# A change to a kernel

A Trainium2 kernel in raw Bass. Each change is traced through the code before it is run; then its result is given, and at the end why.

## The inputs

From the reference program:

~~~python
kernel_name = 'mk_prb_d1_jaxref_r4_2dd148'
~~~

The reference program's inputs, by name, type and shape:

~~~text
L0_attn_x: float32 [4, 1024, 256]
L0_attn_Wq: float32 [256, 256]
L0_attn_bq: float32 [256]
L0_attn_Wk: float32 [256, 256]
L0_attn_bk: float32 [256]
L0_attn_Wv: float32 [256, 256]
L0_attn_bv: float32 [256]
L0_attn_Wo: float32 [256, 256]
L0_attn_bo: float32 [256]
L0_ffn_router_w: float32 [16, 256]
L0_ffn_router_b: float32 [16]
L0_ffn_w1: float32 [1024, 256]
L0_ffn_b1: float32 [1024]
L0_ffn_w2: float32 [256, 1024]
L0_ffn_b2: float32 [256]
~~~

## The kernel

This version passes the check below. Parts that the changes do not touch are left out, as marked.

~~~python
from contextlib import ExitStack
import numpy as np
import concourse.bass as bass
from concourse import mybir
F32 = mybir.dt.float32
BF16 = mybir.dt.bfloat16
I32 = mybir.dt.int32
ALU = mybir.AluOpType
ACT = mybir.ActivationFunctionType
AX = mybir.AxisListType
P = 128
B, T, D = 4, 1024, 256
H, HD = 16, 16
F, NBLK, TOPK = 1024, 16, 4
NT = T // P
KB = D // P
FB = F // P
GH = 4
NG = H // GH
GROUPS = B * NG
HALF = 512
QTR = 256
VW = HD + 1
OW = 32
NTERM = 6
NPIECE = 3
KROWS = NTERM * HD
SROWS = KROWS + NPIECE
Q_PIECE = (0, 1, 2, 0, 1, 0)
K_PIECE = (0, 0, 0, 1, 1, 2)
BIG = 1e30
LOWEST = -3e38
EPS = 1e-5
SCALE = 1.0 / float(HD) ** 0.5
RSQRT_MAGIC = float(0x5F3759DF)
NEWTON = 3
LN_CHAIN = 3 + 3 * NEWTON
LN_STEPS = 2 * NT + LN_CHAIN
FIRST_STEPS = 2 * NT + 2 * (1 + 3)
WARM = 15
UNITS = [(c, j) for c in range(2) for j in range(NT) if j * P < (c + 1) * HALF]
NU = len(UNITS)
MAXU = [(3, 0, 512), (2, 0, 384), (1, 0, 256), (0, 0, 128), (4, 0, 512), (5, 0, 512), (6, 0, 512), (7, 0, 512),
        (7, 1, 512), (6, 1, 384), (5, 1, 256), (4, 1, 128)]
HALF_OF = [i // 4 for i, c, w in MAXU]
BANKS, P_COLS, STACKS = 7, 2304, 3
MOST = 4
RUNS = ((0, 1, 2, 3), (4, 5, 6, 7), (8, 9, 10, 11))
AHEAD = NU * GH + 8
SPARE = 4000
STACK_INC = 16 * 2
Y_INC = 16 * 2
PIECES_INC = 16 * 2 * NTERM
def chain(b, r):
    return b * 4 + r - 1
def diagonal(c, j):
    return j * P >= c * HALF
def hid(b, q, *blocks):
    return [("hid", b, q, m) for m in blocks]
def ffn(b, *tiles):
    return [("ffn", b, t, part) for t in tiles for part in range(2)]
def proj(b, *halves):
    return [("proj", b, r, c) for r, c in halves]
def xnT_of(b, *pairs):
    return [("xnT", b, u) for u in pairs]
def values_of(b, *tiles):
    return [("v", b, t) for t in tiles]
def out_of(b, *pairs):
    return [("out", b, u) for u in pairs]
COST = {"hid": 2 * 4 * QTR, "masked": 2 * 4 * QTR + QTR, "ffn": FB // 2 * 4 * D, "proj": KB * 4 * HALF, "v": KB * 4 * (D + NBLK),
        "xnT": 4 * 2 * P, "chosenT": NT * P, "out": 4 * 4 * D, "outl": 3 * 4 * D, "maxT": P, "bo": KB * 4 * D}
ON_S = ("xnT", "proj", "v", "hid")
FIRST = (xnT_of(0, 0, 1) + proj(0, (0, 0), (1, 0)) + xnT_of(0, 2, 3) + proj(0, (0, 1), (1, 1))
         + values_of(0, *range(NT)) + proj(0, (2, 0), (2, 1), (3, 0), (3, 1)) + [("bo",), ("chosenT", 0)]
         + hid(0, 0, *range(FB)))
def cost(what):
    return COST["masked" if what[:2] == ("hid", 0) else what[0]]
def after(k, works):
    return [(k, what) for what in works]
def group_work(b, g):
# ... lines 81 to 111 left out
            w += after(4, proj(b + 1, (3, 0))) + after(5, proj(b + 1, (3, 1)))
        if b:
            w += after(6, hid(b, 2, 2, 3, 4, 5, 6, 7) + ffn(b, 4, 5))
        else:
            w += after(7, ffn(b, 6))
    else:
        if more:
            w += after(0, values_of(b + 1, *range(NT)))
        if b:
            w += after(0, hid(b, 3, *range(FB)) + ffn(b, 6, 7))
            if not more:
                w += after(9, out_of(b, 0, 1))
        else:
            w += after(6, ffn(b, 7))
    return w
def width(k):
    c, j = UNITS[k]
    return (c + 1) * HALF - max(c * HALF, j * P)
def shared(k):
    return HALF // width(k)
def masked_late(n, k):
    return diagonal(*UNITS[k]) and (False)
def regions():
    owner, at, over = [-4 * NU] * (P_COLS // P), [], []
    for u in range(-3 * NU, GROUPS * NU):
        w = width(u % NU) // P
        first = min(range(len(owner) - w + 1), key=lambda i: (max(owner[i:i + w]), sum(owner[i:i + w])))
        if u >= 0:
            at.append(first * P)
            over.append(max(owner[first:first + w]))
        owner[first:first + w] = [u] * w
    return at, over
PROBS_AT, PROBS_OVER = regions()
READ = {"ffn": 810, "maxT": 500, "chosenT": 1500, "out": 1450, "outl": 800, "bo": 900,
        "hid": 830, "xnT": 1140, "proj": 1380, "v": 830}
CHORE = {"norm": 4900, "turn": 2900, "route": 3000, "found": 6000, "stats": 800, "variance": 1800, "guess": 1000,
         "newton": 1450}
LATE, FREED, HANDED = 460, 370, 420
SPLIT, PLACE = 1200, 16000
GATED, GATES = 500, 20000
POOL = {"gate": 2700, "split": 3600, "sin": 5640, "cos": 5640, "add": 5640, "high": 2500, "rest": 5100, "mid": 2500,
        "low": 5100, "xn": 1580, "bias": 5700}
CHAIN = ("sin", "cos", "add", "high", "rest", "mid", "low")
RELOAD = 60000
NORMALISED = {0: 1, 3: 2, 7: 3}
def arrange():
    order, bank, before = [], {}, {}
    clock, free, user, reader = 0, [0] * BANKS, [None] * BANKS, [None] * BANKS
    ready = {"scalar": 0, "vector": 0}
    maxima = [("max", n, j) for n in range(GROUPS) for j in range(NU * GH)]
    scored, maxed, summed, exps, begun = 0, 0, 0, {}, False
    placed, chores = {}, []
    to_turn = [(n, half) for n in range(GROUPS) for half in range(2)]
# ... lines 165 to 167 left out
    def pool_work(ready, *works):
        pool_todo.extend((ready, what) for what in works)
# ... lines 170 to 183 left out
    def engine_of(kind):
        return "scalar" if kind in ON_S or kind == "score" else "vector"
    def may_fill(kind):
        engine = engine_of(kind)
        held = sum(reader[i] == engine and free[i] > clock for i in range(BANKS))
        return min(free) <= clock and held < MOST
    def fill(what, columns):
        nonlocal clock
        at = min(range(BANKS), key=lambda i: free[i])
        clock = max(clock, free[at]) + columns
        if user[at] is not None:
            before[what] = user[at]
        bank[what], user[at], reader[at] = at, what, engine_of(what[0])
        return at
    def read(what, at, columns):
        engine = engine_of(what[0])
        ready[engine] = max(ready[engine], clock + LATE) + columns
        free[at] = ready[engine] + FREED
    def do_max():
        nonlocal maxed, wide
        what = maxima[maxed]
        i, c, w = MAXU[what[2] // GH]
        order.append(what)
        wide = w > P
        maxed += 1
        read(what, fill(what, w), 5 * w // 2 + (160 if i > 3 and c == 0 else 310))
        n, k = (maxed - 1) // (NU * GH), (maxed - 1) % (NU * GH) + 1
        if k in (4 * GH, NU * GH):
            pool_work(ready["vector"], ("split", n, 0 if k == 4 * GH else 1))
    def do_score(n, k, h):
        nonlocal scored, wide
        what = ("score", n, k, h)
# ... lines 216 to 225 left out
    def run_end():
        at = summed % NU
        return summed + sum(len(run) for run in RUNS if at in run)
    def do_norm():
        chore = next(chore for chore in chores if chore[2][0] == "norm")
        chores.remove(chore)
        chores.insert(0, (0, 0, chore[2]))
        do_chore()
    def do_run():
        nonlocal summed, clock
        stop = run_end()
        while any(what[0] == "norm" for _, _, what in chores):
            do_norm()
        clock = max(clock, exps[stop * GH], values_free if summed % NU in (0, 4) else 0) + 500
        for u in range(summed, stop):
            order.append(("pv", u))
            clock += 4 * width(u % NU)
        summed = stop
        if stop % NU in (0, 4):
            chores.append((clock, scored + 8, ("norm", (stop - 1) // NU, 0 if stop % NU else 1)))
    def work_ready(what):
        return what[0] != "ffn" or what[1] == 0 or gated.get((what[1], what[2] // 2, 2 * what[3] + 1), clock + 1) <= clock
    def do_work(works):
        nonlocal clock, wide
        what = works.pop(0)
# ... lines 251 to 282 left out
    def chore_ready():
        able = [chore for chore in chores if chore[0] <= clock]
        return able and (ready["vector"] <= clock or any(due <= scored for _, due, _ in able))
# ... lines 286 to 294 left out
        what = chore[2]
# ... lines 296 to 304 left out
    def turn_ready():
        return bool(to_turn) and split.get(to_turn[0], clock + 1) <= clock
    def do_turn():
        work = to_turn.pop(0)
        do_work([("maxT",) + work])
        placed[work] = ready["vector"] + PLACE
    def max_ready():
        return maxed < len(maxima) and maxed < scored + AHEAD and may_fill("max")
    def wide_max_ready():
        return max_ready() and MAXU[maxima[maxed][2] // GH][2] > P
    def score_ready(n, k):
        if k in (0, 4) and placed.get((n, k // 4), clock + 1) > clock:
            return False
        return may_fill("score")
# ... lines 319 to 334 left out
    for n in range(GROUPS):
# ... lines 336 to 341 left out
        for i in range(NU * GH):
# ... lines 343 to 347 left out
            while True:
# ... lines 349 to 360 left out
                elif may_work and done + cost(works[0]) / 2 <= share - SPARE:
                    if not wide and wide_max_ready():
                        do_max()
                    done += do_work(works)
# ... lines 365 to 372 left out
                    clock += 50
        while works:
            do_work(works)
    for what in LAST:
        if what == "run":
            do_run()
        elif what == "norm":
            do_norm()
        else:
            do_work([what])
    pool.extend(what for _, what in pool_todo)
    return order, bank, before, pool
LAST = ["run", "norm"] + [("outl", t) for t in range(NT // 2, NT)]
ORDER, BANK, BEFORE, POOL_ORDER = arrange()
SPLITS = {what[1:]: i for i, what in enumerate(what for what in POOL_ORDER if what[0] == "split")}
STEPS = ORDER[len(FIRST):]
S_ORDER = [what for what in ORDER if what[0] in ON_S + ("score",)]
M_ORDER = [what if what[0] == "score" else what[:3] for what in ORDER
           if what[0] in READ and what[0] not in ON_S and (what[0] != "ffn" or what[3] == 1) or what[0] == "max"
           or what[0] == "score" and masked_late(*what[1:3])]
S_COUNT = {what: n + 1 for n, what in enumerate(S_ORDER)}
M_COUNT = {what: n + 1 for n, what in enumerate(M_ORDER)}
def block_kernel(nc, x, wqT, bq, wkT, bk, wvT, bv, woT, bo, rwT, rb, w1T, b1, w2T, b2,
                 cos_c, sin_c, ident_c, identb_c, tri_c, late_tri_c, sel_c, wo_last_c, term_scratch, max_scratch, y_scratch, gate_scratch, out):
    with ExitStack() as ctx:
        def sb(name, shape, dt=F32):
            return ctx.enter_context(nc.sbuf_tensor(name, shape, dt))
        def sem(name):
            return ctx.enter_context(nc.semaphore(name))
        banks = ctx.enter_context(nc.psum_tensor("banks", [P, BANKS, HALF], F32))
        o_bank = ctx.enter_context(nc.psum_tensor("o_bank", [P, HALF], F32))
        x_sb = sb("x_sb", [P, NT, D])
        xnT = sb("xnT", [P, 2, KB, T])
        acc = sb("acc", [P, NT, D])
        wq_sb = sb("wq_sb", [P, KB, D])
        wk_sb = sb("wk_sb", [P, KB, D])
        wv_sb = sb("wv_sb", [P, KB, D + NBLK])
        wo_sb = sb("wo_sb", [P, KB, D])
        w1_sb = sb("w1_sb", [P, KB, F])
        w2_sb = sb("w2_sb", [P, FB, D])
        bqk_sb = sb("bqk_sb", [P, 2, KB])
        bv_sb = sb("bv_sb", [P, KB])
        rb_sb = sb("rb_sb", [P, NBLK])
# ... lines 416 to 423 left out
        late_tri = sb("late_tri", [P, P], BF16)
        gates = sb("gates", [P, 2, FB, QTR], BF16)
        pieces = sb("pieces", [P, 2, NPIECE, T], BF16)
        q_st = sb("q_st", [P, STACKS, GH, T], BF16)
        k_st = sb("k_st", [P, STACKS, GH, T], BF16)
        v_sb = sb("v_sb", [P, 2, NT, H, VW])
        probs = sb("probs", [P, GH, P_COLS])
        hT = sb("hT", [P, FB, QTR])
        rope_sb = sb("rope_sb", [P, 2, 2, T])
        yT = rope_sb[:, 0]
# ... lines 434 to 475 left out
        s_fill = sem("s_fill")
        s_out = sem("s_out")
        m_fill = sem("m_fill")
# ... lines 479 to 509 left out
        def rope_pair(r):
            return rope_sb[:, r % 2, 0, :], rope_sb[:, r % 2, 1, :]
        block = ctx.enter_context(nc.Block())
        @block.sync
        def _(sp):
# ... lines 515 to 539 left out
            def term_rows(b, r, t):
                return term_scratch[b % 2, r, :, :, t].rearrange("c d n -> (c d) n")
            def load_acc(b, h):
                if b:
                    sp.wait_ge(stored[h], b * 16)
                t = slice(h * NT // 2, (h + 1) * NT // 2)
                sp.dma_start(acc[:, t, :], x_rows[b][:, t, :]).then_inc(acc_in[h], 16)
            def load_x(b):
                sp.wait_ge(s_out, S_COUNT["xnT", b - 1, NT // 2 - 1])
                sp.dma_start(x_sb[:], x_rows[b]).then_inc(x_in, 16)
            def store_out(b, h):
                sp.wait_ge(m_out, M_COUNT["out", b, 2 * h + 1])
                t = slice(h * NT // 2, (h + 1) * NT // 2)
                sp.dma_start(out_rows[b, :, t, :], acc[:, t, :]).then_inc(stored[h], 16)
            def store_first_pieces(r):
                for piece, done in enumerate((first_high, first_mid, first_low)):
                    sp.wait_ge(done, 2 * r + 2)
                    for t in range(NTERM):
                        if (Q_PIECE, K_PIECE)[r][t] == piece:
                            sp.dma_start(term_rows(0, r, t)[0:GH * HD], pieces[0:GH * HD, r, piece, :]).then_inc(
                                first_out[r], 16)
            def store_other_pieces(r):
                for t in range(NTERM):
                    piece = (Q_PIECE, K_PIECE)[r][t]
                    sp.dma_start(term_rows(0, r, t)[GH * HD:P], pieces[GH * HD:P, r, piece, :]).then_inc(
                        pieces_out[0], 16)
            def load_first_stack():
                for qk, stack in enumerate((q_st, k_st)):
                    sp.wait_ge(first_out[qk], NTERM * 16)
                    heads = term_scratch[0, qk, 0:GH]
                    sp.dma_start(stack[0:KROWS, 0], heads.rearrange("c d t n -> (d t) c n")).then_inc(stacked[0], 16)
            def store_pieces(b, r):
                for piece, done in enumerate((high_done, mid_done, low_done)):
                    sp.wait_ge(done, chain(b, r))
                    for t in range(NTERM):
                        if (Q_PIECE, K_PIECE)[r % 2][t] == piece:
                            sp.dma_start(term_rows(b, r, t), pieces[:, r % 2, piece, :]).then_inc(
                                pieces_out[r // 2], 16)
            def load_stacks(n):
                if n >= GROUPS:
                    return
                b, g = n // NG, n % NG
                mb, at = g // 2, n % STACKS
                sp.wait_ge(pieces_out[mb], (b + 1) * PIECES_INC)
                if n >= STACKS:
                    sp.wait_ge(s_out, S_COUNT["score", n - STACKS, NU - 1, GH - shared(NU - 1)])
                for qk, stack in enumerate((q_st, k_st)):
                    heads = term_scratch[b % 2, 2 * mb + qk, (g % 2) * GH:(g % 2 + 1) * GH]
                    sp.dma_start(stack[0:KROWS, at], heads.rearrange("c d t n -> (d t) c n")).then_inc(stacked[at], 16)
            def place_maxima(n, half):
                if n >= GROUPS:
                    return
                sp.wait_ge(m_out, M_COUNT["maxT", n, half])
                if n:
                    sp.wait_ge(max_rows[half], n * 16)
                sp.dma_start(max_scratch[half], max_pcT[:, half, :]).then_inc(max_out[half], 16)
                sp.wait_ge(max_out[half], (n + 1) * 16)
                sp.dma_start(q_st[KROWS:SROWS, n % STACKS, :, half * HALF:(half + 1) * HALF],
                             max_scratch[half].rearrange("(k c i) m -> k c (i m)", k=NPIECE, c=GH)).then_inc(
                                 max_rows[half], 16)
            def store_chosen(b):
                if b >= 3:
                    for buffer in range(2):
                        sp.wait_ge(gates_in[buffer], (b - 2) * 2 * 32)
                sp.wait_ge(m_out, M_COUNT["chosenT", b])
                sp.dma_start(gate_scratch[b % 2], chosenT[:]).then_inc(chosen_out, 16)
            def load_gates(b, q):
                if b == 1 and q == 1:
                    sp.wait_ge(s_out, S_COUNT["hid", 0, 3, FB - 1])
                elif b > 1 or q > 1:
                    sp.wait_ge(gated, (b * 4 + q - 5) * FB // 2)
                if q == 0:
                    sp.wait_ge(chosen_out, b * 16)
                tokens = slice(q * QTR, (q + 1) * QTR)
                for i in range(2):
                    rows = gate_scratch[b % 2].rearrange("(m i) t -> i m t", i=2)[i, :, tokens]
                    sp.dma_start(gates[i * 64:(i + 1) * 64, q % 2], rows.partition_broadcast(64)).then_inc(
                        gates_in[q % 2], 16)
            def store_y(n, c):
                b = n // NG
                if b >= 2 and n % NG == 0:
                    sp.wait_ge(y_in[c], (b - 1) * Y_INC)
                sp.wait_ge(normed, 2 * n + c + 1)
                sp.dma_start(y_scratch[b % 2, n % NG, :, c * HALF:(c + 1) * HALF], o_norm[:, c, :]).then_inc(y_out[c], 16)
            def load_y(b, c, first, stop):
                sp.wait_ge(y_out[c], (b * NG + stop) * 16)
                sp.wait_ge(low_done, chain(min(b + 1, B - 1), 2))
                if b:
                    sp.wait_ge(m_fill, M_COUNT["out", b - 1, 3])
                at = first % 2 * GH * HD
                values = y_scratch[b % 2, first:stop, :, c * HALF:(c + 1) * HALF]
                values = values.rearrange("g (h v) q -> (g h) v q", h=GH)[:, 0:HD, :]
                sp.dma_start(yT[at:at + (stop - first) * GH * HD, first // 2, c * HALF:(c + 1) * HALF],
                             values).then_inc(y_in[c], 16)
# ... lines 634 to 644 left out
            for b in range(B):
# ... lines 646 to 666 left out
                elif not more:
                    sp.wait_ge(s_out, S_COUNT["xnT", B - 1, NT // 2 - 1])
                    sp.dma_start(wo_last, wo_last_c).then_inc(wo_last_in, 16)
                place_maxima(n + 1, 1)
# ... lines 671 to 704 left out
            for u in range(2, 4):
                sp.wait_ge(m_out, M_COUNT["outl", 2 * u + 1])
                t = slice(2 * u, 2 * u + 2)
                sp.dma_start(out_rows[B - 1, :, t, :], acc[:, t, :]).then_inc(stored[1], 16)
# ... lines 709 to 711 left out
        def _(pool):
            def rotate(step, b, r):
                y, y2 = rope_pair(r)
                if step == "sin":
                    pool.wait_ge(turned, chain(b, r))
                    nc.gpsimd.tensor_tensor(y2, y2, sin_sb[:], ALU.mult).then_inc(rotated, 1)
                elif step == "cos":
                    nc.gpsimd.tensor_tensor(y, y, cos_sb[:], ALU.mult).then_inc(rotated, 1)
                else:
                    pool.wait_ge(rotated, chain(b, r) * 2)
                    nc.gpsimd.tensor_tensor(y, y, y2, ALU.add).then_inc(roped, 1)
# ... lines 723 to 743 left out
            def gate(b, q, pair):
                pool.wait_ge(s_out, S_COUNT["hid", b, q, 2 * pair + 1])
                if pair == 0:
                    pool.wait_ge(gates_in[q % 2], (b * 2 + q // 2 - 1) * 32)
                blocks = slice(2 * pair, 2 * pair + 2)
                nc.gpsimd.tensor_tensor(hT[:, blocks, :], hT[:, blocks, :], gates[:, q % 2, blocks, :],
                                        ALU.mult).then_inc(gated, 1)
            def normalise_x(b, t):
                if t == 0:
                    pool.wait_ge(ln_step, FIRST_STEPS + b * LN_STEPS)
                nc.gpsimd.tensor_scalar(x_sb[:, t, :], x_sb[:, t, :], mv[:, t, 0:1], rstd[:, t:t + 1],
                                        ALU.subtract, ALU.mult).then_inc(xn_ready, 1)
            def split_maxima(n, half):
                if n == 0 and half == 0:
                    pool.wait_ge(pad_set, 7)
                pool.wait_ge(m_out, M_COUNT["max", n, (NU if half else 4) * GH - 1])
                if n:
                    pool.wait_ge(m_out, M_COUNT["maxT", n - 1, half])
                top = row_max[:, n % 2, half].rearrange("p h i -> p (h i)")
                done = 4 * SPLITS[n, half]
# ... lines 764 to 773 left out
            def add_biases(b, h):
                t = slice(h * NT // 2, (h + 1) * NT // 2)
                pool.wait_ge(acc_in[h], b * 16 + 16)
                nc.gpsimd.tensor_tensor(acc[:, t, :], acc[:, t, :], bo_sb[:, None, :].broadcast_to([P, NT // 2, D]),
                                        ALU.add).then_inc(acc_ready[h], 1)
# ... lines 779 to 790 left out
            pool.wait_ge(chosen_ready, 1)
            pool.wait_ge(m_out, M_COUNT["bo",])
            nc.gpsimd.tensor_tensor(bo_sb[:], bo_sb[:], b2_sb, ALU.add).then_inc(ones_set, 1)
            pool.wait_ge(ones_set, 3)
            add_biases(0, 0)
            add_biases(0, 1)
            pool.wait_ge(rope_in, 32)
            for r in (2, 3):
                for step in CHAIN[0:3]:
                    rotate(step, 0, r)
            for what in POOL_ORDER:
                if what[0] == "gate":
                    gate(*what[1:])
                elif what[0] == "split":
                    split_maxima(*what[1:])
                elif what[0] == "xn":
                    normalise_x(*what[1:])
                elif what[0] == "bias":
                    add_biases(*what[1:])
                elif what[0] in CHAIN[0:3]:
                    rotate(*what)
                else:
                    split(*what)
        @block.scalar
        def _(act):
            def filled(*what):
                act.wait_ge(s_fill, S_COUNT[what])
                return banks[:, BANK[what], :]
            def first_high_piece(r, c):
                half = slice(c * HALF, (c + 1) * HALF)
                y, _ = rope_pair(r)
                act.wait_ge(first_rope, 2 * r + c + 1)
                nc.scalar.activation(pieces[:, r, 0, half], y[:, half], ACT.Copy).then_inc(first_high, 1)
            def first_mid_piece(r, c):
                half = slice(c * HALF, (c + 1) * HALF)
                _, y2 = rope_pair(r)
                act.wait_ge(first_rest, 2 * r + c + 1)
                nc.scalar.activation(pieces[:, r, 1, half], y2[:, half], ACT.Copy).then_inc(first_mid, 1)
            def take_xnT(b, u):
                t = slice(2 * u * P, 2 * (u + 1) * P)
                bank = filled("xnT", b, u)
                nc.scalar.activation(xnT[:, b % 2, :, t], bank.rearrange("p (k n) -> p k n", k=KB),
                                     ACT.Copy).then_inc(s_out, 1)
            def take_projection(b, r, c):
                mb, qk = r // 2, r % 2
                y, _ = rope_pair(r)
                bank = filled("proj", b, r, c)
                if c == 0 and (b or r >= 2):
                    if b or r >= 4:
                        act.wait_ge(low_done, chain(b, r - 2))
                    else:
                        act.wait_ge(first_low, 2 * r - 2)
                nc.scalar.activation(y[:, c * HALF:(c + 1) * HALF], bank, ACT.Identity,
                                     bias=bqk_sb[:, qk, mb:mb + 1]).then_inc(s_out, 1)
            def take_v(b, t):
                bank = filled("v", b, t)
                nc.scalar.activation(v_sb[:, b % 2, t, :, 0:HD], bank[:, 0:D].rearrange("p (h d) -> p h d", h=H),
                                     ACT.Copy)
                nc.scalar.activation(raw_logits[:, t, :], bank[:, D:D + NBLK], ACT.Copy).then_inc(s_out, 1)
            def hidden(b, q, m):
                if m == 0 and (b or q):
                    act.wait_ge(m_fill, M_COUNT[("ffn", b, 2 * q - 1) if q else ("ffn", b - 1, NT - 1)])
                nc.scalar.activation(hT[:, m, :], filled("hid", b, q, m)[:, 0:QTR], ACT.Relu,
                                     bias=b1_sb[:, m:m + 1]).then_inc(s_out, 1)
            def exp(n, k, h):
                c, j = UNITS[k]
                w = (c + 1) * HALF - max(c * HALF, j * P)
                u = n * NU + k
                if h == 0 and PROBS_OVER[u] >= 0:
                    act.wait_ge(pv_done, PROBS_OVER[u] + 1)
                if masked_late(n, k):
                    act.wait_ge(m_out, M_COUNT["score", n, k, h])
                bank = filled("score", n, k, h)[:, 0:shared(k) * w].rearrange("p (h w) -> p h w", w=w)
                nc.scalar.activation(probs[:, h:h + shared(k), PROBS_AT[u]:PROBS_AT[u] + w], bank, ACT.Exp,
                                     scale=SCALE).then_inc(s_out, 1)
            def take(what):
                if what[0] == "xnT":
                    take_xnT(*what[1:])
                elif what[0] == "proj":
                    take_projection(*what[1:])
                elif what[0] == "v":
                    take_v(*what[1:])
                elif what[0] == "hid":
                    hidden(*what[1:])
            act.wait_ge(pad_set, 1)
            nc.scalar.activation(warm[:, 1:2], warm[:, 0:1], ACT.Exp)
            act.wait_ge(bqk_in, 32)
            for what in FIRST:
                if what == ("v", 0, 0):
                    act.wait_ge(ones_set, 1)
                if what == ("hid", 0, 0, 0):
                    act.wait_ge(bias_in, 16 * 5)
                take(what)
                if what == ("proj", 0, 0, 1):
# ... lines 885 to 899 left out
            for what in STEPS:
                if what[0] == "score":
                    exp(*what[1:])
                else:
                    take(what)
        @block.tensor
        def _(pe):
            def free_bank(*what):
                if what in BEFORE:
                    if BEFORE[what] in S_COUNT:
                        pe.wait_ge(s_out, S_COUNT[BEFORE[what]])
                    else:
                        pe.wait_ge(m_out, M_COUNT[BEFORE[what]])
                return banks[:, BANK[what], :]
            def turn_x(b, u):
                pe.wait_ge(xn_ready, b * NT + 2 * u + 2)
                bank = free_bank("xnT", b, u)
                for k in range(KB):
                    for i in range(2):
                        at = (2 * k + i) * P
                        last = nc.tensor.transpose(bank[:, at:at + P], x_sb[:, 2 * u + i, k * P:(k + 1) * P], ident[:])
                last.then_inc(s_fill, 1)
            def project(b, r, c):
                mb, w = r // 2, (wq_sb, wk_sb)[r % 2]
                if r == 0:
                    pe.wait_ge(s_out, S_COUNT["xnT", b, 2 * c + 1])
                bank = free_bank("proj", b, r, c)
                for k in range(KB):
                    last = nc.tensor.matmul(bank, w[:, k, mb * P:(mb + 1) * P],
                                            xnT[:, b % 2, k, c * HALF:(c + 1) * HALF],
                                            start=(k == 0), stop=(k == KB - 1))
                last.then_inc(s_fill, 1)
            def values(b, t):
                bank = free_bank("v", b, t)
                for k in range(KB):
                    last = nc.tensor.matmul(bank[:, 0:D + NBLK], xnT[:, b % 2, k, t * P:(t + 1) * P], wv_sb[:, k, :],
                                            start=(k == 0), stop=(k == KB - 1))
                last.then_inc(s_fill, 1)
            def turn_chosen(b):
                pe.wait_ge(chosen_ready, b + 1)
                bank = free_bank("chosenT", b)
                for t in range(NT):
                    last = nc.tensor.transpose(bank.bitcast(BF16)[0:NBLK, t * P:(t + 1) * P], chosen[:, t, :], identb[:])
                last.then_inc(m_fill, 1)
            def hidden(b, q, m):
                bank = free_bank("hid", b, q, m)
                tokens = slice(q * QTR, (q + 1) * QTR)
                for k in range(KB):
                    last = nc.tensor.matmul(bank[:, 0:QTR], w1_sb[:, k, m * P:(m + 1) * P], xnT[:, b % 2, k, tokens],
                                            start=(k == 0), stop=(b > 0 and k == KB - 1))
                if b == 0:
                    if q == 0 and m == 0:
                        pe.wait_ge(m_out, M_COUNT["chosenT", 0])
                    last = nc.tensor.matmul(bank[:, 0:QTR], sel[:, m, :], chosenT[:, tokens], start=False, stop=True)
                last.then_inc(s_fill, 1)
            def ffn_tile(b, t, part):
                bank = free_bank("ffn", b, t) if part == 0 else banks[:, BANK["ffn", b, t], :]
                for m in range(part * FB // 2, (part + 1) * FB // 2):
                    if t % 2 == 0 and b == 0:
                        pe.wait_ge(s_out, S_COUNT["hid", b, t // 2, m])
                    elif t % 2 == 0 and m % 2 == 0:
                        pe.wait_ge(gated, (b * 4 + t // 2 - 4) * FB // 2 + m // 2 + 1)
                    last = nc.tensor.matmul(bank[:, 0:D], hT[:, m, t % 2 * P:(t % 2 + 1) * P], w2_sb[:, m, :],
                                            start=(m == 0), stop=(m == FB - 1))
                if part == 1:
                    last.then_inc(m_fill, 1)
            def max_unit(n, k, h):
                at = n % STACKS
                if k == 0 and h == 0:
                    pe.wait_ge(stacked[at], (n // STACKS + 1) * STACK_INC)
                i, c, w = MAXU[k]
                bank = free_bank("max", n, k * GH + h)
                nc.tensor.matmul(bank[:, 0:w], q_st[0:KROWS, at, h, i * P:(i + 1) * P],
                                 k_st[0:KROWS, at, h, c * HALF:c * HALF + w], start=True, stop=True).then_inc(m_fill, 1)
            def turn_maxima(n, half):
                pe.wait_ge(max_pcs, 2 * n + half + 1)
                bank = free_bank("maxT", n, half)
                nc.tensor.matmul(bank[:, 0:P], max_pc[:, half, :], identb[:], start=True, stop=True).then_inc(m_fill, 1)
            def biases():
                pe.wait_ge(wo_in, 16)
                pe.wait_ge(bv_spread, 1)
                bank = free_bank("bo")
                for k in range(KB):
                    last = nc.tensor.matmul(bank[:, 0:D], bv_wide[:, k, :], wo_sb[:, k, :], start=(k == 0),
                                            stop=(k == KB - 1))
                last.then_inc(m_fill, 1)
            def out_tiles(b, u):
                if u % 2 == 0:
                    pe.wait_ge(y_in[u // 2], (b + 1) * Y_INC)
                bank = free_bank("out", b, u)
                for i in range(2):
                    t = 2 * u + i
                    for k in range(KB):
                        last = nc.tensor.matmul(bank[:, i * D:(i + 1) * D], yT[:, k, t * P:(t + 1) * P],
                                                wo_sb[:, k, :], start=(k == 0), stop=(k == KB - 1))
                last.then_inc(m_fill, 1)
            def last_out_rest(t):
                if t == NT // 2:
                    pe.wait_ge(y_in[1], B * Y_INC)
                bank = free_bank("outl", t)
                tokens = slice(t * P, (t + 1) * P)
                nc.tensor.matmul(bank[:, 0:D], yT[:, 0, tokens], wo_sb[:, 0, :], start=True, stop=False)
                nc.tensor.matmul(bank[:, 0:D], yT[0:P // 2, 1, tokens], wo_sb[0:P // 2, 1, :], start=False, stop=False)
            def last_out(t):
                i = t - NT // 2
                if i == 0:
                    pe.wait_ge(wo_last_in, 16)
                if i % 2 == 0:
                    pe.wait_ge(normed, 2 * GROUPS + i // 2)
                nc.tensor.matmul(banks[:, BANK["outl", t], 0:D], o_norm[:, 1, i * P:(i + 1) * P], wo_last, start=False,
                                 stop=True).then_inc(m_fill, 1)
            def score(n, k, h):
                c, j = UNITS[k]
                at = n % STACKS
                q0 = max(c * HALF, j * P)
                w = (c + 1) * HALF - q0
                if j == 0 and h == 0:
                    pe.wait_ge(max_rows[c], (n + 1) * 16)
                bank = free_bank("score", n, k, h)
                bank = bank[:, 0:shared(k) * w].rearrange("p (h w) -> p h w", w=w)
                mask = diagonal(c, j) and not masked_late(n, k)
                for i in range(shared(k)):
                    last = nc.tensor.matmul(bank[:, i], k_st[0:SROWS, at, h + i, j * P:(j + 1) * P],
                                            q_st[0:SROWS, at, h + i, q0:q0 + w], start=(i == 0),
                                            stop=i == shared(k) - 1 and not mask)
                if mask:
                    last = nc.tensor.matmul(bank[:, :, 0:P], tri_k, identb[:, None, :].broadcast_to([P, shared(k), P]),
                                            start=False, stop=True)
                last.then_inc(s_fill, 1)
            def pv(u):
                n, k = u // NU, u % NU
                b, g = n // NG, n % NG
                c, j = UNITS[k]
                q0 = max(c * HALF, j * P) - c * HALF
                pe.wait_ge(s_out, S_COUNT["score", n, k, GH - shared(k)])
                if j == 0 and (n or c):
                    pe.wait_ge(normed, 2 * n + c)
                for h in range(GH):
                    last = nc.tensor.matmul(o_bank[h * OW:h * OW + VW, q0:HALF], v_sb[:, b % 2, j, g * GH + h, :],
                                            probs[:, h, PROBS_AT[u]:PROBS_AT[u] + HALF - q0], start=(j == 0),
                                            stop=(j == 4 * c + 3), tile_position=(0, h * OW))
                last.then_inc(pv_done, 1)
            def work(what):
                if what[0] == "xnT":
                    turn_x(*what[1:])
                elif what[0] == "proj":
                    project(*what[1:])
                elif what[0] == "v":
                    values(*what[1:])
                elif what[0] == "chosenT":
# ... lines 1050 to 1061 left out
            for _ in range(WARM):
                nc.tensor.matmul(banks[:, BANKS - 1, :], pieces[:, 0, 0, 0:P], pieces[:, 0, 0, 0:HALF], start=True, stop=True)
            pe.wait_ge(ident_in, 16)
            for what in FIRST:
# ... lines 1066 to 1093 left out
        def _(dve):
            ln_steps = [0]
            steps = [0]
            def filled(*what):
                dve.wait_ge(m_fill, M_COUNT[what])
                return banks[:, BANK[what], :]
            def link(ins):
                steps[0] += 1
                ins.then_inc(dve_step, 1)
                dve.wait_ge(dve_step, steps[0])
            def ln_link(ins):
                ln_steps[0] += 1
                ins.then_inc(ln_step, 1)
                dve.wait_ge(ln_step, ln_steps[0])
            def ln_stats(b, *tiles):
                for t in tiles:
                    if b == 0 and t % 2 == 0:
                        dve.wait_ge((*x_pair_in, x_in)[t // 2], 16)
                    elif b and t == 0:
                        dve.wait_ge(x_in, b * 16 + 16)
                    ln_steps[0] += 1
                    nc.vector.bn_stats(stats[:, t, :], x_sb[:, t, :]).then_inc(ln_step, 1)
            def ln_variance(first, stop):
                dve.wait_ge(ln_step, ln_steps[0])
                for t in range(first, stop):
                    ln_steps[0] += 1
                    nc.vector.bn_aggr(mv[:, t, :], stats[:, t, :]).then_inc(ln_step, 1)
                dve.wait_ge(ln_step, ln_steps[0])
                ln_link(nc.vector.tensor_scalar(var[:, first:stop], mv[:, first:stop, 1], EPS, None, ALU.add))
            def ln_guess(first, stop):
                t = slice(first, stop)
                ln_link(nc.vector.tensor_scalar(guess[:, t], var[:, t].bitcast(I32), 1, None, ALU.logical_shift_right))
                ln_link(nc.vector.tensor_scalar(rstd[:, t].bitcast(I32), guess[:, t], -1.0, RSQRT_MAGIC,
                                                ALU.mult, ALU.add))
            def ln_newton(first, stop):
                t = slice(first, stop)
                ln_link(nc.vector.tensor_tensor(square[:, t], rstd[:, t], rstd[:, t], ALU.mult))
                ln_link(nc.vector.scalar_tensor_tensor(square[:, t], square[:, t], -0.5, var[:, t], ALU.mult, ALU.mult))
                ln_link(nc.vector.scalar_tensor_tensor(rstd[:, t], square[:, t], 1.5, rstd[:, t], ALU.add, ALU.mult))
            def ln_factors(first, stop):
                ln_variance(first, stop)
                dve.wait_ge(rstd_ready, stop // (NT // 2))
                ln_newton(first, stop)
            def ln_apply(*tiles):
                for t in tiles:
                    nc.vector.tensor_scalar(x_sb[:, t, :], x_sb[:, t, :], mv[:, t, 0:1], rstd[:, t:t + 1],
                                            ALU.subtract, ALU.mult).then_inc(xn_ready, 1)
            def turn_halves(b, r):
                y, y2 = rope_pair(r)
                if b:
                    dve.wait_ge(low_done, chain(b, r - 2))
                dve.wait_ge(s_out, S_COUNT["proj", b, r, 1])
                nc.vector.stream_shuffle(y2, y, [p ^ (HD // 2) for p in range(32)]).then_inc(turned, 1)
            def first_rotation(r, c):
                half = slice(c * HALF, (c + 1) * HALF)
                y, y2 = (x[:, half] for x in rope_pair(r))
                dve.wait_ge(s_out, S_COUNT["proj", 0, r, c])
                link(nc.vector.stream_shuffle(y2, y, [p ^ (HD // 2) for p in range(32)]))
                nc.vector.tensor_tensor(y2, y2, sin_sb[:, half], ALU.mult)
                link(nc.vector.tensor_tensor(y, y, cos_sb[:, half], ALU.mult))
                nc.vector.tensor_tensor(y, y, y2, ALU.add).then_inc(first_rope, 1)
            def first_remainder(r, c):
                half = slice(c * HALF, (c + 1) * HALF)
                y, y2 = (x[:, half] for x in rope_pair(r))
                dve.wait_ge(first_high, 2 * r + c + 1)
                nc.vector.tensor_tensor(y2, y, pieces[:, r, 0, half], ALU.subtract).then_inc(first_rest, 1)
            def first_low_piece(r, c):
                half = slice(c * HALF, (c + 1) * HALF)
                _, y2 = rope_pair(r)
                dve.wait_ge(first_mid, 2 * r + c + 1)
                nc.vector.tensor_tensor(pieces[:, r, 2, half], y2[:, half], pieces[:, r, 1, half],
                                        ALU.subtract).then_inc(first_low, 1)
            def route_logits(b):
                dve.wait_ge(s_out, S_COUNT["v", b, NT - 1])
                link(nc.vector.tensor_tensor(logits[:, :, 0:NBLK], raw_logits[:],
                                             rb_sb[:, None, :].broadcast_to([P, NT, NBLK]), ALU.add))
                for t in range(NT):
                    last = nc.vector.max(top8[:, t, :], logits[:, t, 0:NBLK])
                link(last)
            def route_top(b):
                link(nc.vector.tensor_copy(top4[:, :, 0:TOPK], top8[:, :, 0:TOPK]))
                for t in range(NT):
                    last = nc.vector.match_replace(marked[:, t, :], top4[:, t, :], logits[:, t, :], -LOWEST)
                link(last)
                nc.vector.tensor_tensor(chosen[:], marked[:, :, 0:NBLK], logits[:, :, 0:NBLK],
                                        ALU.not_equal if b else ALU.is_equal).then_inc(chosen_ready, 1)
            def take_chosen(b):
                bank = filled("chosenT", b)
                if b == 1:
                    dve.wait_ge(s_out, S_COUNT["hid", 0, 3, FB - 1])
                elif b:
                    dve.wait_ge(chosen_out, (b - 1) * 16)
                nc.vector.tensor_copy(chosenT[:], bank.bitcast(BF16)[0:NBLK, :]).then_inc(m_out, 1)
            def max_unit(n, k, h):
                i, c, w = MAXU[k]
                half, at = i // 4, i % 4
                if c == 1:
                    dve.wait_ge(m_out, M_COUNT["max", n, (4 + at) * GH + h])
                bank = filled("max", n, k * GH + h)
                to = row_max[:, n % 2, half, h, at:at + 1]
                if half and c == 0:
                    ins = nc.vector.tensor_reduce(part_max[:, h, at:at + 1], bank[:, 0:w], AX.X, ALU.max)
                else:
                    least = part_max[:, h, at:at + 1] if half else LOWEST
                    ins = nc.vector.tensor_tensor_reduce(bank[:, 0:w], bank[:, 0:w], tri[:, HALF - w:HALF],
                                                         1.0, least, ALU.add, ALU.max, to)
                ins.then_inc(m_out, 1)
            def mask(n, k, h):
                w = width(k)
                dve.wait_ge(s_fill, S_COUNT["score", n, k, h])
                bank = banks[:, BANK["score", n, k, h], 0:shared(k) * w].rearrange("p (h w) -> p h w", w=w)[:, :, 0:P]
                nc.vector.tensor_tensor(bank, bank, late_tri[:, None, :].broadcast_to([P, shared(k), P]),
                                        ALU.add).then_inc(m_out, 1)
            def copy_maxima(n, half):
                bank = filled("maxT", n, half)
                if n:
                    dve.wait_ge(max_out[half], n * 16)
                nc.vector.tensor_copy(max_pcT[:, half, :], bank[0:NPIECE * GH * 4, 0:P]).then_inc(m_out, 1)
            def add_ffn(b, t):
                bank = filled("ffn", b, t)
                dve.wait_ge(acc_ready[t // 4], b + 1)
                nc.vector.tensor_tensor(acc[:, t, :], acc[:, t, :], bank[:, 0:D], ALU.add).then_inc(m_out, 1)
            def take_biases():
                bank = filled("bo")
                nc.vector.tensor_tensor(bo_sb[:], bo_sb[:], bank[:, 0:D], ALU.add).then_inc(m_out, 1)
            def normalise(n, c):
                dve.wait_ge(pv_done, n * NU + (NU if c else 4))
                if n == 0 and c == 0:
                    dve.wait_ge(ones_set, 3)
                link(nc.vector.transpose(o_bank[:], o_bank[:]))
                heads = o_bank[:].rearrange("p (q v) -> p q v", v=OW)
                link(nc.vector.reciprocal(recip[:], heads[:, :, HD]))
                link(nc.vector.tensor_tensor(heads[:, :, 0:HD], heads[:, :, 0:HD],
                                             recip[:, :, None].broadcast_to([P, HALF // OW, HD]), ALU.mult))
                if n:
                    dve.wait_ge(y_out[c], n * 16)
                nc.vector.transpose(o_norm[:, c, :], o_bank[:]).then_inc(normed, 1)
            def normalise_last():
# ... lines 1232 to 1237 left out
                for part in range(2):
                    q = slice(part * QTR // OW, (part + 1) * QTR // OW)
                    link(nc.vector.tensor_tensor(heads[:, q, 0:HD], heads[:, q, 0:HD],
                                                 recip[:, q, None].broadcast_to([P, QTR // OW, HD]), ALU.mult))
                    q = slice(part * QTR, (part + 1) * QTR)
                    nc.vector.transpose(o_norm[:, 1, q], o_bank[:, q]).then_inc(normed, 1)
            def add_last_out(t):
                bank = filled("outl", t)
                if t % 2 == 0:
                    dve.wait_ge(m_out, M_COUNT["ffn", B - 1, t + 1])
                nc.vector.tensor_tensor(acc[:, t, :], acc[:, t, :], bank[:, 0:D], ALU.add).then_inc(m_out, 1)
            def add_out(b, u):
                bank = filled("out", b, u)
                if u % 2 == 0:
                    dve.wait_ge(m_out, M_COUNT["ffn", b, 2 * u + 3])
                nc.vector.tensor_tensor(acc[:, 2 * u:2 * u + 2, :], acc[:, 2 * u:2 * u + 2, :],
                                        bank.rearrange("p (i n) -> p i n", i=2), ALU.add).then_inc(m_out, 1)
            def take(what):
                if what[0] == "chosenT":
                    take_chosen(*what[1:])
                elif what[0] == "ffn":
                    add_ffn(*what[1:])
                elif what[0] == "maxT":
                    copy_maxima(*what[1:])
                elif what == ("norm", GROUPS - 1, 1):
                    normalise_last()
                elif what[0] == "norm":
                    normalise(*what[1:])
                elif what[0] == "outl":
                    add_last_out(*what[1:])
                elif what[0] == "out":
                    add_out(*what[1:])
# ... lines 1270 to 1343 left out
def kernel(**inputs):
# ... lines 1345 to 1360 left out
    args = [nc.dram_tensor(k, v.shape, mybir.dt.from_np(v.dtype), kind="ExternalInput").ap()
            for k, v in arrays.items()]
    pieces = nc.dram_tensor("term_scratch", [2, 4, P // HD, HD, NTERM, T], BF16, kind="Internal").ap()
    values = nc.dram_tensor("y_scratch", [2, NG, P, T], F32, kind="Internal").ap()
    scratch = nc.dram_tensor("max_scratch", [2, NPIECE * GH * 4, P], BF16, kind="Internal").ap()
    chosen = nc.dram_tensor("gate_scratch", [2, NBLK, T], BF16, kind="Internal").ap()
    out = nc.dram_tensor("out", [B * T, D], F32, kind="ExternalOutput").ap()
# ... lines 1368 to 1371 left out
~~~

## The check

Each version is built for the chip and then run in the instruction-level simulator with its race detector on. The run must end, and the outputs must be finite and agree with the reference within bounds. A version can fail by a data race, a semaphore race, a deadlock, NaN or inf, wrong values, a read of memory that it has not written, or a refusal by the build. The simulator fills memory that was never written with NaN and refuses most reads of bytes that still belong to an earlier tile.

## Change 1, to the kernel above

~~~diff
--- before.py
+++ after.py
@@ -130,7 +130,7 @@
 def shared(k):
     return HALF // width(k)
 def masked_late(n, k):
-    return diagonal(*UNITS[k]) and (False)
+    return diagonal(*UNITS[k]) and (width(k) <= QTR and n >= 12)
 def regions():
     owner, at, over = [-4 * NU] * (P_COLS // P), [], []
     for u in range(-3 * NU, GROUPS * NU):
~~~

### Trace

1. The diff has one hunk. `masked_late(n, k)` turns from always false into `diagonal(*UNITS[k]) and (width(k) <= QTR and n >= 12)`. It reaches `M_ORDER`/`M_COUNT` (so every `m_out` target), PE `score` (`mask`, `stop`), ACT `exp` (extra `m_out` wait), and DVE `mask` (PSUM bank in place, `late_tri`). The bodies of `do_score`, `work` and the DVE step loop are not printed in full.

2. Which units change? `UNITS` is c=0, j=0..3 (k=0..3), then c=1, j=0..7 (k=4..11), so NU=12. Diagonal units are k=0..3 and k=8..11, with widths 512, 384, 256, 128 in each half. Those at most 256 are k=2, 3, 10, 11. `shared` is 2 for width 256 and 4 for width 128, so score keys are h=0,2 and h=0: 3 per half, 6 per group. GROUPS=16, so n=12..15 adds 24 entries, all in batch 3.

3. Do the counts agree? `M_ORDER` keeps `what if what[0] == "score"`, the full four-part key; `exp` looks up `M_COUNT["score", n, k, h]` with the same key. `S_COUNT` still holds every score once. `mask` ends in `.then_inc(m_out, 1)`, one per key. Later targets shift together because all readers use `M_COUNT`. The DVE caller of `mask` lies in omitted lines; no printed line contradicts a call in `STEPS` order.

4. PE, first trip n=12, k=2, h=0: w=256, bank viewed as `[P, 2, 256]`. `mask` is False, so i=0 has start and i=1 has stop, then `last.then_inc(s_fill, 1)`. Does i=1 accumulate on stale data? Its columns 256..511 are disjoint from those of i=0; the Trainium skill's PSUM page says the first matmul's flag clears the whole bank's bits, so i=1 overwrites. At k=3, four 128-column pieces behave the same. At k=0, n=12, width 512 still uses the `tri_k` matmul.

5. Is the bank ordered among three engines? PE writes, DVE waits `dve.wait_ge(s_fill, S_COUNT["score", n, k, h])`, adds, raises `m_out`; ACT does `act.wait_ge(m_out, M_COUNT["score", n, k, h])` before `filled` and reads. The next fill's `free_bank` waits `s_out` for that score, since the key is found in `S_COUNT` first. ACT raised it after the DVE add, so the new PE write follows both. Same-bank overlap is closed.

6. Is the add legal and right? One PSUM input and one SBUF input, fp32 output into PSUM: the PSUM page allows one PSUM tensor input and 4-byte writes. The view takes columns 0..127 of each width-w piece, which start at q0=j*P, the diagonal tile. `late_tri` is `[P, P]` bf16, broadcast over `shared(k)`. Its contents and load come from `late_tri_c` in omitted lines; a dedicated argument and tile exist for it. `mask` names no wait for that load, so an earlier unseen wait has to supply it.

7. Can DVE now wait for something behind itself? At k=2, DVE waits for PE score (12,2,0). PE first waited at k=0 on `max_rows[0]` 13*16, which needs DVE `maxT` for (12,0). `score_ready` requires `placed`, set in `do_turn`, so that `maxT` precedes in `ORDER`. At k=10 the same holds for half 1 through k=4.

8. Other PE waits before a masked score: `pv` needs earlier exps, each of which needs a mask earlier in `ORDER`; `normed` needs a norm already emitted; `ffn` needs `gated`. Pool may sit in `split_maxima` waiting for `m_out`; in `arrange` that work is queued only after the max was appended. For the last trip, n=15, k=11, h=0, `pv` unit 191 comes in the closing "run", after the score. Does a bank cycle arise? `BEFORE` names an earlier user only. No cycle is visible.

9. Semaphore race on `m_out`: all printed increments come from DVE, whose queue the skill describes as strict FIFO, so the added increments keep the threshold order.

10. Weighing: the riskiest new access is the DVE in-place add on a score bank between PE and ACT, closed by the `s_fill` wait in `mask` and the `m_out` wait in `exp`. What remains is the unseen call and load of `late_tri`. The forecast is a pass.

Verdict before the run: it passes the check (chance of passing: 83 in 100).

### Result

The version deadlocked.

~~~text
DeadlockException: Deadlock detected!
simulate(): machine quiescent with 32 timeline(s) still parked — deadlock:
  core 0 I-11263: parked on SemWait { wait: SyncWait { sync_type: semaphore, id: 125, ant_name: Some("m_fill"), wait_mode: sem_ge_imm, wait_value: Some(733), wait_reg: None }, receive_overhead_ns: 7 }
  core 0 I-1299: parked on SemWait { wait: SyncWait { sync_type: semaphore, id: 126, ant_name: Some("m_out"), wait_mode: sem_ge_imm, wait_value: Some(742), wait_reg: None }, receive_overhead_ns: 8 }
  core 0 I-2954: parked on SemWait { wait: SyncWait { sync_type: semaphore, id: 123, ant_name: Some("s_fill"), wait_mode: sem_ge_imm, wait_value: Some(669), wait_reg: None }, receive_overhead_ns: 8 }
  core 0 I-590: parked on SemWait { wait: SyncWait { sync_type: semaphore, id: 126, ant_name: Some("m_out"), wait_mode: sem_ge_imm, wait_value: Some(747), wait_reg: None }, receive_overhead_ns: 0 }
  core 0 I-7957: parked on SemWait { wait: SyncWait { sync_type: semaphore, id: 126, ant_name: Some("m_out"), wait_mode: sem_ge_imm, wait_value: Some(733), wait_reg: None }, receive_overhead_ns: 29 }
[cut]
~~~

## Trying a fix

The printed part of the message parks `m_fill` at 733, `m_out` at 733, 742 and 747, and `s_fill` at 669; the rest is cut. Only DVE among these waiters can want `m_fill` 733, in `filled`. The `m_out` 733 wait is likely PE's in `free_bank`, wanting the item DVE has not taken. `M_COUNT` serves both semaphores, and change 1 puts late scores into `M_ORDER`. DVE's `mask` adds one to `m_out` for each, but PE's `score` raises only `s_fill`. `m_fill` thus falls one behind per late score, and PE cannot go on to make up the count. A repair can supply one PE increment of `m_fill` per late score, in `M_ORDER` order. Doing so in `score` also mends the `m_fill` waits in `hidden` and `load_y`, with no second table.

~~~diff
--- before.py
+++ after.py
@@ -1023,4 +1023,6 @@
                                             q_st[0:SROWS, at, h + i, q0:q0 + w], start=(i == 0),
                                             stop=i == shared(k) - 1 and not mask)
+                    if i == 0 and masked_late(n, k):
+                        last.then_inc(m_fill, 1)
                 if mask:
                     last = nc.tensor.matmul(bank[:, :, 0:P], tri_k, identb[:, None, :].broadcast_to([P, shared(k), P]),
~~~

Every late score has `shared(k)` of 2 or 4, so its first matmul can raise `m_fill` once and its last still raises `s_fill`, each instruction with one increment. All `m_fill` increments stay on PE in queue order, so thresholds match `M_COUNT` again. The early increment publishes no data, as `mask` waits on `s_fill`. What remains is the unprinted `late_tri` load and call of `mask`, or a second fault hidden by this one; a pass is likely. Chance of passing: 88 in 100.

The patched version passed the check.

The run confirms that one PE increment of `m_fill` per late score cures the fault, though the patched version was not run on a chip. The patch adds and removes no wait. The try's "Only DVE among these waiters" is not supported: ACT's `hidden` and SP's `load_y` also wait on `m_fill`, and the message names no engine. It guessed at PE's wait. The `mask` call and `late_tri` load remain unprinted. A separate count table for `m_fill` would also serve, if every reader used it.

## Why change 1 failed

The code gives the rule: a target must not be below the count that its semaphore has when the awaited item is done, nor above what the semaphore can reach while the waiter is parked. In the first kernel `masked_late` was always false, so no score stood in `M_ORDER` and one table fitted both semaphores.

A chip would hang too, though not run there: the Trainium skill's page on hangs lists unsatisfiable semaphore waits, and the failing version's `m_fill` total, 24 short, can never reach its last targets.

The trace in hindsight. Step 3 went wrong: "Later targets shift together because all readers use `M_COUNT`." It checked that the new entries raise `m_out` and assumed that this covered every reader. Step 1 had left `m_fill` off its list.

Step 4 quoted `last.then_inc(s_fill, 1)` for a masked score, which left the missing increment in plain view. Setting it beside `dve.wait_ge(m_fill, M_COUNT[what])` gives a shortfall of one after the first masked score.

Steps 7 and 8 looked for cycles in schedule order without counting `m_fill`, so "No cycle is visible" was unsupported. Step 8 also says that each earlier exp needs a mask; only the exp of a late score waits for one on DVE. Step 9 counted only `m_out`. The arithmetic of step 2 (6 per group, 24 in all) holds, as does the bank ordering in step 5. The riskiest access named in step 10 was not the fault.

To carry over. When a change adds entries to an order list whose counts serve as targets for more than one semaphore, check for each of those semaphores that every new entry has an increment at its place in the list, or give that semaphore its own counts.
